# A change to a kernel

A Trainium2 kernel in Tile for eight cores. Each change is traced through the code before it is run; then its result is given, and at the end why.

## The inputs

From the reference program:

~~~python
kernel_name = 'mk_seq_postln_d1_jaxref_r8_513749'
_drawn_inputs = setup_float32
def setup_float32(seed: int=0):
    np.random.seed(seed)
    _w = jnp.asarray
    def _L0_attn_setup():
        import jax, jax.numpy as jnp
        import numpy as np
        import math
        FEATURE_DIM = 128
        NUM_HEADS = 16
        HEAD_SIZE = FEATURE_DIM // NUM_HEADS
        key = jax.random.key(0)
        ks = jax.random.split(key, 5)
        B, T, C = (4, 256, FEATURE_DIM)
        scale = 1.0 / math.sqrt(C)
        x = jax.random.normal(ks[0], (B, T, C), dtype=jnp.float32)
        W_qkv = jax.random.uniform(ks[1], (3 * C, C), jnp.float32, -scale, scale)
        b_qkv = jax.random.uniform(ks[2], (3 * C,), jnp.float32, -scale, scale)
        W_out = jax.random.uniform(ks[3], (C, C), jnp.float32, -scale, scale)
        b_out = jax.random.uniform(ks[4], (C,), jnp.float32, -scale, scale)
        return {'x': x, 'W_qkv': W_qkv, 'b_qkv': b_qkv, 'W_out': W_out, 'b_out': b_out}
    _L0_attn_in = _L0_attn_setup()
    def _L0_ffn_setup():
        import jax, jax.numpy as jnp
        import numpy as np
        NUM_EXPERTS = 8
        TOP_K = 2
        ROUTE_SCALE = 1.0
        DIM = 128
        HID = 128
        B, S = (2, 512)
        key = jax.random.key(0)
        ks = jax.random.split(key, 9)
        sc = 0.05
        return {'x': jax.random.normal(ks[0], (B, S, DIM), dtype=jnp.float32), 'gate_w': jax.random.normal(ks[1], (NUM_EXPERTS, DIM), dtype=jnp.float32) * sc, 'w1': jax.random.normal(ks[2], (NUM_EXPERTS, HID, DIM), dtype=jnp.float32) * sc, 'w2': jax.random.normal(ks[3], (NUM_EXPERTS, DIM, HID), dtype=jnp.float32) * sc, 'w3': jax.random.normal(ks[4], (NUM_EXPERTS, HID, DIM), dtype=jnp.float32) * sc, 'sw1': jax.random.normal(ks[5], (HID, DIM), dtype=jnp.float32) * sc, 'sw2': jax.random.normal(ks[6], (DIM, HID), dtype=jnp.float32) * sc, 'sw3': jax.random.normal(ks[7], (HID, DIM), dtype=jnp.float32) * sc, 'expert_bias': jnp.zeros((NUM_EXPERTS,), dtype=jnp.float32)}
    _L0_ffn_in = _L0_ffn_setup()
    _d = {'L0_attn_x': _L0_attn_in['x'], 'L0_attn_W_qkv': _L0_attn_in['W_qkv'], 'L0_attn_b_qkv': _L0_attn_in['b_qkv'], 'L0_attn_W_out': _L0_attn_in['W_out'], 'L0_attn_b_out': _L0_attn_in['b_out'], 'L0_ffn_gate_w': _L0_ffn_in['gate_w'], 'L0_ffn_w1': _L0_ffn_in['w1'], 'L0_ffn_w2': _L0_ffn_in['w2'], 'L0_ffn_w3': _L0_ffn_in['w3'], 'L0_ffn_sw1': _L0_ffn_in['sw1'], 'L0_ffn_sw2': _L0_ffn_in['sw2'], 'L0_ffn_sw3': _L0_ffn_in['sw3'], 'L0_ffn_expert_bias': _L0_ffn_in['expert_bias']}
    _x0 = _d['L0_attn_x']
    _d['L0_attn_x'] = jax.random.normal(jax.random.fold_in(jax.random.key(0), 1), (32, 256, 128), dtype=_x0.dtype)
    del _x0
    return _d
def setup_float32(seed=0):
    import zlib
    import numpy as np
    out = dict(_drawn_inputs(seed))
    spreads = {'L0_ffn_expert_bias': (0.0, 0.31)}
    factors = {'L0_ffn_gate_w': 2.791}
    for name, (base, spread) in spreads.items():
        noise = np.random.default_rng([zlib.crc32(name.encode()), seed]).standard_normal(out[name].shape)
        drawn = base * np.exp(spread * noise) if base else spread * noise
        out[name] = jnp.asarray(drawn.astype(out[name].dtype))
    for name, factor in factors.items():
        out[name] = (out[name] * factor).astype(out[name].dtype)
    return out
def setup_inputs():
    return {k: jnp.asarray(v).astype(jnp.bfloat16) for k, v in setup_float32(0).items()}
~~~

## The kernel

This version passes the check below.

~~~python
import contextlib
import ml_dtypes
import numpy as np
import concourse.bass as bass
from concourse import mybir
BF = mybir.dt.bfloat16
F32 = mybir.dt.float32
I32 = mybir.dt.int32
U32 = mybir.dt.uint32
ACTF = mybir.ActivationFunctionType
ALU = mybir.AluOpType
NB = 4
T = 256
NH = 16
EPS = 1e-5
GROUPS = [list(range(8))]
SCALE = float(8 ** -0.5)
def input_shard_spec():
    ax = ("core_a", "core_b", "hbm")
    return {
        "L0_attn_x": (ax, None, None),
        "L0_ffn_w1": (ax, None, None),
        "L0_ffn_w2": (ax, None, None),
        "L0_ffn_w3": (ax, None, None),
    }
def kernel(tc, ins, outs):
    nc = tc.nc
    out = outs[0]
    bf = ml_dtypes.bfloat16
    cen_d = nc.inline_tensor((np.eye(128) - 1.0 / 128).astype(bf), name="cen")
    hm = np.zeros((128, 4), np.float32)
    for p in range(128):
        hm[p, (p // 8) % 4] = 1.0
    iot = np.tile(np.arange(8, dtype=np.float32)[None, :], (128, 1))
    cst_d = nc.inline_tensor(np.concatenate([hm, iot], axis=1), name="cst")
    ident_d = nc.inline_tensor(np.eye(128).astype(bf), name="ident")
    es = contextlib.ExitStack()
    const = es.enter_context(tc.sbuf_pool(name="const", bufs=1))
    work = es.enter_context(tc.sbuf_pool(name="work", bufs=2))
    hpool = es.enter_context(tc.sbuf_pool(name="hp", bufs=3))
    ppool = es.enter_context(tc.sbuf_pool(name="pp", bufs=12))
    ps_s = es.enter_context(tc.psum_pool(name="ps_s", bufs=2))
    ps_av = es.enter_context(tc.psum_pool(name="ps_av", bufs=1))
    ps_m = es.enter_context(tc.psum_pool(name="ps_m", bufs=3))
    xv = ins["L0_attn_x"][:, :, :].rearrange("b (p t) c -> p b t c", t=2)
    xn = const.tile([128, NB, 2, 128], BF, name="xn")
    wqkv_n = const.tile([128, 3, 128], BF, name="wqkv_n")
    ident = const.tile([128, 128], BF, name="ident_sb")
    cst = const.tile([128, 12], F32, name="cst_sb")
    bcol = const.tile([128, 3], BF, name="bcol")
    nc.sync.dma_start(out=xn[:, 0], in_=xv[:, 0])
    nc.scalar.dma_start(out=wqkv_n[:], in_=ins["L0_attn_W_qkv"][:, :].rearrange("(a p) c -> p a c", p=128))
    nc.gpsimd.dma_start(out=ident[:], in_=ident_d[:, :])
    nc.gpsimd.dma_start(out=cst[:], in_=cst_d[:, :])
    bv = ins["L0_attn_b_qkv"][:].rearrange("(h t d) -> h d t", t=3, d=8)
    for i in range(3):
        nc.gpsimd.dma_start(out=bcol[:, i:i + 1], in_=bv[:, :, i].unsqueeze(2))
    nc.sync.dma_start(out=xn[:, 1:4], in_=xv[:, 1:4])
    wn = const.tile([128, 3, 2, 128], BF, name="wn")
    for i, n in enumerate(("w1", "w3", "w2")):
        nc.sync.dma_start(out=wn[:, i, 0, :], in_=ins["L0_ffn_" + n][0, :, :])
        nc.sync.dma_start(out=wn[:, i, 1, :], in_=ins["L0_ffn_s" + n][:, :])
    wo_n = const.tile([128, 128], BF, name="wo_n")
    nc.sync.dma_start(out=wo_n[:], in_=ins["L0_attn_W_out"][:, :])
    cen = const.tile([128, 128], BF, name="cen_sb")
    nc.sync.dma_start(out=cen[:], in_=cen_d[:, :])
    gw_n = const.tile([8, 128], BF, name="gw_n")
    nc.sync.dma_start(out=gw_n[:], in_=ins["L0_ffn_gate_w"][:, :])
    bocol = const.tile([128, 1], BF, name="bocol")
    nc.gpsimd.dma_start(out=bocol[:], in_=ins["L0_attn_b_out"][:].unsqueeze(1))
    ebias = const.tile([128, 8], BF, name="ebias")
    nc.gpsimd.dma_start(out=ebias[:], in_=ins["L0_ffn_expert_bias"][:].unsqueeze(0).to_broadcast([128, 8]))
    hmask, iota = cst[:, 0:4], cst[:, 4:12]
    nc.scalar.preload_act_table(ACTF.Exp)
    ones = const.tile([1, 128], BF, name="ones")
    nc.vector.memset(ones[:], 1.0)
    wT = const.tile([128, 3, 16, 8], BF, name="wT")
    xT = const.tile([128, NB, T], BF, name="xT")
    qT = const.tile([128, NB, T], BF, name="qT")
    kT = const.tile([128, NB, T], BF, name="kT")
    kM = const.tile([128, NB, 4, T], BF, name="kM")
    va = const.tile([128, NB, 2, NH, 9], BF, name="va")
    nc.gpsimd.memset(va[:], 1.0)
    wTf = wT[:].rearrange("p t h d -> p t (h d)")
    def transposes(dst_ps, srcs):
        for i, s in enumerate(srcs):
            nc.tensor.transpose(dst_ps[:, i, :], s, ident[:])
    def x_tr(b):
        pt = ps_m.tile([128, 2, 128], BF, name="pxt", tag="m")
        transposes(pt, [xn[:, b, 0, :], xn[:, b, 1, :]])
        nc.vector.tensor_copy(xT[:, b, :], pt[:].rearrange("p a b -> p (a b)"))
    def qk(b, head=False):
        pq = ps_m.tile([128, 2, T], F32, name="pq", tag="m")
        for i in (1, 0):
            nc.tensor.matmul(pq[:, i, :], wTf[:, i, :], xT[:, b, :], start=True, stop=True)
        if head:
            nc.scalar.activation(qT[:, b, :], pq[:, 0, :], ACTF.Identity, bias=bcolf[:, 0:1], scale=1.0)
        nc.vector.tensor_scalar(out=kT[:, b, :], in0=pq[:, 1, :], scalar1=bcolf[:, 1:2], scalar2=None, op0=ALU.add)
        if not head:
            nc.vector.tensor_scalar(out=qT[:, b, :], in0=pq[:, 0, :], scalar1=bcolf[:, 0:1], scalar2=None, op0=ALU.add)
        for j in range(4):
            eng = nc.vector if head else nc.gpsimd
            eng.tensor_scalar(out=kM[:, b, j, :], in0=kT[:, b, :], scalar1=hmask[:, j:j + 1], scalar2=None, op0=ALU.mult)
    def vproj(b):
        pv = ps_m.tile([128, 2, 128], F32, name="pv", tag="m")
        for t in range(2):
            nc.tensor.matmul(pv[:, t, :], xT[:, b, t * 128:(t + 1) * 128], wTf[:, 2, :], start=True, stop=True)
        nc.vector.tensor_copy(va[:, b, :, :, 0:8], pv[:].rearrange("p t (h d) -> p t h d", d=8))
    bcolf = const.tile([128, 3], F32, name="bcolf")
    x_tr(0)
    pw = ps_m.tile([128, 3, 128], BF, name="pw0", tag="m")
    transposes(pw, [wqkv_n[:, i, :] for i in range(3)])
    nc.scalar.copy(wT[:], pw[:].rearrange("p a c -> p (a c)").rearrange("p (h t d) -> p t h d", t=3, d=8))
    nc.vector.tensor_copy(bcolf[:], bcol[:])
    qk(0, head=True)
    wTo = const.tile([128, 3, 2, 128], BF, name="wTo")
    wTa = const.tile([128, 8, 3, 128], BF, name="wTa")
    woT = const.tile([128, 128], BF, name="woT")
    gT = const.tile([128, 8], BF, name="gT")
    brow = const.tile([1, 128], BF, name="brow")
    def weights1():
        for i in range(2):
            pw = ps_m.tile([128, 2, 128], BF, name="pw", tag="m")
            transposes(pw, [wn[:, i, 0, :], wn[:, i, 1, :]])
            nc.vector.tensor_copy(wTo[:, i], pw[:])
        pw = ps_m.tile([128, 3, 128], F32, name="pwc", tag="m")
        for k in range(2):
            nc.tensor.matmul(pw[:, k, :], wn[:, 2, k, :], cen[:], start=True, stop=True)
        nc.tensor.matmul(pw[:, 2, :], wo_n[:], cen[:], start=True, stop=True)
        nc.vector.tensor_copy(wTo[:, 2], pw[:, 0:2, :])
        nc.vector.tensor_copy(woT[:], pw[:, 2, :])
    def weights_gather():
        with tc.collective(replica_groups=GROUPS, shared_outs=[wTa[:]], sems=1) as cc:
            (recv,) = cc.sems
            inc = cc.remote_dma_broadcast_einops(wTa[:], wTc[:], remote_sem=recv, repeat="R p i c -> S p R i c")
            cc.wait_inc(recv, inc, acquire=[wTa[:]])
    wTc = const.tile([128, 3, 128], BF, name="wTc")
    def weights2():
        nc.gpsimd.tensor_copy(wTc[:], wTo[:, :, 0, :])
        pg = ps_m.tile([128, 8], BF, name="pgw", tag="m")
        nc.tensor.transpose(pg[:], gw_n[:], ident[0:8, 0:8])
        nc.vector.tensor_copy(gT[:], pg[:])
        pb = ps_m.tile([1, 128], F32, name="pbr", tag="m")
        nc.tensor.matmul(pb[:], bcol[:, 2:3], woT[:], start=True, stop=False)
        nc.tensor.matmul(pb[:], bocol[:], cen[:], start=False, stop=True)
        nc.vector.tensor_copy(brow[:], pb[:])
    def w_of(i, e):
        return wTa[:, e, i, :] if e < 8 else wTo[:, i, 1, :]
    pavs = {}
    def score_exp(b, s):
        j, i0 = s // 2, 2 * (s % 2)
        sc = ps_s.tile([128, 2, 2, T], F32, name="sc", tag="sc")
        for kt in range(2):
            for ii in range(2):
                i = i0 + ii
                nc.tensor.matmul(sc[:, ii, kt, :], kM[32 * i:32 * i + 32, b, j, kt * 128:(kt + 1) * 128],
                                 qT[32 * i:32 * i + 32, b, :], start=True, stop=True, tile_position=(32 * i, 0))
        pe = ppool.tile([128, 2, 2, T], BF, name="pe")
        nc.scalar.activation(pe[:], sc[:], ACTF.Exp, scale=SCALE)
        return pe
    def av_mm(b, s, pe):
        j, i0 = s // 2, 2 * (s % 2)
        if s == 0:
            pavs[b] = ps_av.tile([128, 2, NH, 9], F32, name="pav", tag="av")
        pav = pavs[b]
        for ii in range(2):
            h = 4 * (i0 + ii) + j
            for qt in range(2):
                for kt in range(2):
                    nc.tensor.matmul(pav[:, qt, h, :], pe[:, ii, kt, qt * 128:(qt + 1) * 128], va[:, b, kt, h, :],
                                     start=(kt == 0), stop=(kt == 1))
    x1 = const.tile([128, 8, 128], BF, name="x1")
    x1T = const.tile([128, NB, T], BF, name="x1T")
    sB = const.tile([128, 8, NB * T], BF, name="sB")
    ys = {}
    def rstd(var, n, eng):
        v = work.tile([128, n], F32, name=f"rv{n}")
        eng.tensor_scalar(out=v[:], in0=var, scalar1=EPS, scalar2=None, op0=ALU.add)
        y = work.tile([128, n], F32, name=f"ry{n}")
        eng.tensor_scalar(out=y[:].bitcast(I32), in0=v[:].bitcast(I32), scalar1=-0.5, scalar2=float(0x5F3759DF),
                          op0=ALU.mult, op1=ALU.add)
        t = work.tile([128, n], F32, name=f"rt{n}")
        for _ in range(3):
            eng.tensor_tensor(out=t[:], in0=y[:], in1=y[:], op=ALU.mult)
            eng.tensor_tensor(out=t[:], in0=t[:], in1=v[:], op=ALU.mult)
            eng.tensor_scalar(out=t[:], in0=t[:], scalar1=-0.5, scalar2=1.5, op0=ALU.mult, op1=ALU.add)
            eng.tensor_tensor(out=y[:], in0=y[:], in1=t[:], op=ALU.mult)
        return y
    def ln_stats(y_ps, n):
        st = work.tile([128, n, 6], F32, name=f"st{n}")
        mv = work.tile([128, n, 2], F32, name=f"mv{n}")
        for t in range(n):
            nc.vector.bn_stats(out=st[:, t, :], in_=y_ps[:, t, :])
            nc.vector.bn_aggr(out=mv[:, t, :], in_=st[:, t, :])
        return mv
    def ln_apply(y_ps, dst, rs, n):
        nc.vector.tensor_tensor(out=dst, in0=y_ps, in1=rs[:].unsqueeze(2).to_broadcast([128, n, 128]), op=ALU.mult)
    def post1(b):
        pav = pavs[b]
        rden = work.tile([128, 2, NH, 1], F32, name="rden")
        nc.vector.reciprocal(rden[:], pav[:, :, :, 8:9])
        av = work.tile([128, 2, NH, 8], BF, name="av")
        nc.vector.tensor_tensor(out=av[:], in0=pav[:, :, :, 0:8], in1=rden[:].to_broadcast([128, 2, NH, 8]), op=ALU.mult)
        pt = ps_m.tile([128, 2, 128], BF, name="pat", tag="m")
        transposes(pt, [av[:, t].rearrange("p h d -> p (h d)") for t in range(2)])
        avT = work.tile([128, 2, 128], BF, name="avT")
        nc.vector.tensor_copy(avT[:], pt[:])
        ys[b] = avT
    def post2(b, eng):
        avT = ys[b]
        py = ps_m.tile([128, 2, 128], F32, name="py", tag="m")
        for t in range(2):
            nc.tensor.matmul(py[:, t, :], xT[:, b, t * 128:(t + 1) * 128], cen[:], start=True, stop=False)
            nc.tensor.matmul(py[:, t, :], ones[:, 0:128], brow[:], start=False, stop=False)
            nc.tensor.matmul(py[:, t, :], avT[:, t, :], woT[:], start=False, stop=True)
        mv = ln_stats(py, 2)
        rs = rstd(mv[:, :, 1], 2, eng)
        ln_apply(py[:], x1[:, 2 * b:2 * b + 2, :], rs, 2)
    def post3(b):
        pt = ps_m.tile([128, 2, 128], BF, name="px1", tag="m")
        transposes(pt, [x1[:, 2 * b + t, :] for t in range(2)])
        nc.vector.tensor_copy(x1T[:, b, :], pt[:].rearrange("p a b -> p (a b)"))
    def routing(b0, nb):
        n = 2 * nb
        pg = ps_m.tile([128, n, 8], F32, name="pg", tag="m")
        for k in range(n):
            nc.tensor.matmul(pg[:, k, :], x1T[:, b0 + k // 2, (k % 2) * 128:(k % 2) * 128 + 128], gT[:], start=True, stop=True)
        sg = work.tile([128, n, 8], F32, name=f"sg{n}")
        nc.scalar.activation(sg[:], pg[:], ACTF.Tanh, scale=0.5)
        nc.vector.tensor_scalar(out=sg[:], in0=sg[:], scalar1=0.5, scalar2=0.5, op0=ALU.mult, op1=ALU.add)
        vb = work.tile([128, n, 8], F32, name=f"vb{n}")
        nc.vector.tensor_tensor(out=vb[:], in0=sg[:], in1=ebias[:].unsqueeze(1).to_broadcast([128, n, 8]), op=ALU.add)
        mx = work.tile([128, n, 8], F32, name=f"mx{n}")
        ix = work.tile([128, n, 8], U32, name=f"ix{n}")
        for t in range(n):
            nc.vector.max(mx[:, t, :], vb[:, t, :])
        for t in range(n):
            nc.vector.max_index(ix[:, t, :], mx[:, t, :], vb[:, t, :])
        mk = work.tile([128, 2, n, 8], F32, name=f"mk{n}")
        for c in range(2):
            nc.vector.tensor_tensor(out=mk[:, c], in0=iota.unsqueeze(1).to_broadcast([128, n, 8]),
                                    in1=ix[:, :, c:c + 1].to_broadcast([128, n, 8]), op=ALU.is_equal)
        nc.vector.tensor_tensor(out=mk[:, 0], in0=mk[:, 0], in1=mk[:, 1], op=ALU.add)
        ss = work.tile([128, n, 8], BF, name=f"ss{n}")
        nc.vector.tensor_tensor(out=ss[:], in0=mk[:, 0], in1=sg[:], op=ALU.mult)
        pst = ps_m.tile([8, n, 128], BF, name="pst", tag="m")
        for t in range(n):
            nc.tensor.transpose(pst[:, t, :], ss[:, t, :], ident[:])
        sT = work.tile([8, n, 128], BF, name=f"sT{n}")
        nc.vector.tensor_copy(sT[:], pst[:])
        for e in range(8):
            nc.sync.dma_start(out=sB[:, e, b0 * T:(b0 + nb) * T],
                              in_=sT[e:e + 1].rearrange("o a b -> o (a b)").unsqueeze(1).to_broadcast([1, 128, nb * T]))
    xs1 = const.tile([128, 8, NB * T], BF, name="xs1")
    xs2 = const.tile([128, 8, NB * T], BF, name="xs2")
    x1Tf = x1T[:].rearrange("p b t -> p (b t)")
    def scale_x(e, c0, n, eng2):
        sl = slice(c0, c0 + n)
        nc.vector.tensor_tensor(out=xs1[:, e, sl], in0=x1Tf[:, sl], in1=sB[:, e, sl], op=ALU.mult)
        eng2.tensor_tensor(out=xs2[:, e, sl], in0=xs1[:, e, sl], in1=sB[:, e, sl], op=ALU.mult)
    def xa(e, sl):
        return xs1[:, e, sl] if e < 8 else x1Tf[:, sl]
    def xb(e, sl):
        return xs2[:, e, sl] if e < 8 else x1Tf[:, sl]
    bs = const.tile([128, 9, 768], BF, name="bs")
    def b_pre(e, c0, n):
        pb = ps_m.tile([128, n], F32, name="pb", tag="m")
        nc.tensor.matmul(pb[:], w_of(1, e), xb(e, slice(c0, c0 + n)), start=True, stop=True)
        nc.vector.tensor_copy(bs[:, e, c0:c0 + n], pb[:])
    ot0 = const.tile([128, 6, 128], BF, name="ot0")
    ot1 = const.tile([128, 2, 128], BF, name="ot1")
    ev0 = const.tile([128, 8, 6, 128], BF, name="ev0")
    ev1 = const.tile([128, 8, 2, 128], BF, name="ev1")
    EORD = [8, 0, 1, 2, 3, 4, 5, 6, 7]
    fill = {k: [] for k in range(40)}
    def add(k, f, *a):
        fill[k].append((f, a))
    add(0, vproj, 0)
    for b in range(1, 4):
        add(2 * b - 2, x_tr, b)
        add(2 * b - 1, qk, b)
        add(2 * b, vproj, b)
    add(7, weights1)
    add(8, weights2)
    add(9, weights_gather)
    for b in range(3):
        add(8 * b + 9, post1, b)
        add(8 * b + 10, post2, b, nc.gpsimd)
        add(8 * b + 13, post3, b)
    add(22, routing, 0, 2)
    for e in range(8):
        add(25 + e // 2, scale_x, e, 0, 512, nc.gpsimd)
    for k, e in enumerate(EORD):
        add(26 + k // 2, b_pre, e, 0, 512)
    add(30, routing, 2, 1)
    pend = None
    for s in range(32):
        pe = score_exp(s // 8, s % 8)
        if pend is not None:
            av_mm(*pend)
        pend = (s // 8, s % 8, pe)
        for f, a in fill[s]:
            f(*a)
    av_mm(*pend)
    post1(3)
    for e in range(8):
        scale_x(e, 512, 256, nc.gpsimd)
    for e in EORD:
        b_pre(e, 512, 256)
    y0 = [ps_m.tile([128, 3, 128], F32, name="y0", tag="m") for _ in range(2)]
    for k, e in enumerate(EORD):
        pa = ps_s.tile([128, 768], F32, name="pa", tag="sc")
        nc.tensor.matmul(pa[:, 0:512], w_of(0, e), xa(e, slice(0, 512)), start=True, stop=True)
        nc.tensor.matmul(pa[:, 512:768], w_of(0, e), xa(e, slice(512, 768)), start=True, stop=True)
        sa = hpool.tile([128, 768], BF, name="sa")
        nc.scalar.activation(sa[:], pa[:], ACTF.Silu)
        hh = hpool.tile([128, 768], BF, name="hh")
        nc.vector.tensor_tensor(out=hh[:], in0=sa[:], in1=bs[:, e, :], op=ALU.mult)
        for t in range(6):
            nc.tensor.matmul(y0[t // 3][:, t % 3, :], hh[:, t * 128:(t + 1) * 128], w_of(2, e),
                             start=(k == 0 and t % 3 == 0), stop=False, skip_group_check=True)
        if k == 0:
            post2(3, nc.vector)
        if k == 2:
            post3(3)
            routing(3, 1)
    for t in range(6):
        nc.tensor.matmul(y0[t // 3][:, t % 3, :], x1Tf[:, t * 128:(t + 1) * 128], cen[:], start=False,
                         stop=(t % 3 == 2), skip_group_check=True)
    for g in range(2):
        mv = ln_stats(y0[g], 3)
        rs = rstd(mv[:, :, 1], 3, nc.gpsimd)
        ln_apply(y0[g][:], ot0[:, 3 * g:3 * g + 3, :], rs, 3)
    with tc.collective(replica_groups=GROUPS, shared_outs=[ev0[:]], sems=1) as cc:
        (recv,) = cc.sems
        inc = cc.remote_dma_broadcast_einops(ev0[:], ot0[:], remote_sem=recv, repeat="R p t c -> S p R t c")
        cc.wait_inc(recv, inc, acquire=[ev0[:]])
    ov = out[:, :, :].rearrange("(r b) (p t) c -> p r b (t c)", r=8, t=2)
    for b in range(3):
        nc.sync.dma_start(out=ov[:, :, b, :], in_=ev0[:, :, 2 * b:2 * b + 2, :].rearrange("p r t c -> p r (t c)"))
    y1 = ps_av.tile([128, 2, 128], F32, name="y1", tag="av")
    sl = slice(768, 1024)
    for k, e in enumerate(EORD):
        if e < 8:
            scale_x(e, 768, 256, nc.vector)
        pa = ps_s.tile([128, 2, 512], F32, name="pa1", tag="sc")
        nc.tensor.matmul(pa[:, 0, 0:256], w_of(0, e), xa(e, sl), start=True, stop=True)
        nc.tensor.matmul(pa[:, 1, 0:256], w_of(1, e), xb(e, sl), start=True, stop=True)
        sa = hpool.tile([128, 256], BF, name="sa1")
        nc.scalar.activation(sa[:], pa[:, 0, 0:256], ACTF.Silu)
        hh = hpool.tile([128, 256], BF, name="hh1")
        nc.vector.tensor_tensor(out=hh[:], in0=pa[:, 1, 0:256], in1=sa[:], op=ALU.mult)
        for t in range(2):
            nc.tensor.matmul(y1[:, t, :], hh[:, t * 128:(t + 1) * 128], w_of(2, e),
                             start=(k == 0 and t == 0), stop=False, skip_group_check=True)
    for t in range(2):
        nc.tensor.matmul(y1[:, t, :], x1Tf[:, 768 + t * 128:768 + (t + 1) * 128], cen[:], start=False,
                         stop=(t == 1), skip_group_check=True)
    mv = ln_stats(y1, 2)
    rs = rstd(mv[:, :, 1], 2, nc.vector)
    ln_apply(y1[:], ot1[:], rs, 2)
    with tc.collective(replica_groups=GROUPS, shared_outs=[ev1[:]], sems=1) as cc:
        (recv,) = cc.sems
        inc = cc.remote_dma_broadcast_einops(ev1[:], ot1[:], remote_sem=recv, repeat="R p t c -> S p R t c")
        cc.wait_inc(recv, inc, acquire=[ev1[:]])
    nc.sync.dma_start(out=ov[:, :, 3, :], in_=ev1[:].rearrange("p r t c -> p r (t c)"))
    es.close()
~~~

## The check

Each version is built for the chip and then run in the instruction-level simulator with its race detector on. The run must end, and the outputs must be finite and agree with the reference within bounds. A version can fail by a data race, a semaphore race, a deadlock, NaN or inf, wrong values, a read of memory that it has not written, or a refusal by the build. The simulator fills memory that was never written with NaN and refuses most reads of bytes that still belong to an earlier tile. Tile gives a tile its slot at its first write; tiles of one tag take their slots in the order in which the code first writes them, while other ready work may be reordered; a deadlock over slots is found when the kernel is built.

## Change 1, to the kernel above

~~~diff
--- before.py
+++ after.py
@@ -33,28 +33,27 @@
         hm[p, (p // 8) % 4] = 1.0
     iot = np.tile(np.arange(8, dtype=np.float32)[None, :], (128, 1))
     cst_d = nc.inline_tensor(np.concatenate([hm, iot], axis=1), name="cst")
-    ident_d = nc.inline_tensor(np.eye(128).astype(bf), name="ident")
     es = contextlib.ExitStack()
     const = es.enter_context(tc.sbuf_pool(name="const", bufs=1))
     work = es.enter_context(tc.sbuf_pool(name="work", bufs=2))
-    hpool = es.enter_context(tc.sbuf_pool(name="hp", bufs=3))
+    hpool = es.enter_context(tc.sbuf_pool(name="hp", bufs=4))
     ppool = es.enter_context(tc.sbuf_pool(name="pp", bufs=12))
-    ps_s = es.enter_context(tc.psum_pool(name="ps_s", bufs=2))
+    ps_s = es.enter_context(tc.psum_pool(name="ps_s", bufs=3))
     ps_av = es.enter_context(tc.psum_pool(name="ps_av", bufs=1))
-    ps_m = es.enter_context(tc.psum_pool(name="ps_m", bufs=3))
+    ps_m = es.enter_context(tc.psum_pool(name="ps_m", bufs=1))
+    ET = mybir.EngineType
+    es.enter_context(tc.manual_schedule(engines={ET.PE, ET.Activation}))
     xv = ins["L0_attn_x"][:, :, :].rearrange("b (p t) c -> p b t c", t=2)
     xn = const.tile([128, NB, 2, 128], BF, name="xn")
     wqkv_n = const.tile([128, 3, 128], BF, name="wqkv_n")
     ident = const.tile([128, 128], BF, name="ident_sb")
     cst = const.tile([128, 12], F32, name="cst_sb")
-    bcol = const.tile([128, 3], BF, name="bcol")
+    bcol = const.tile([128, 2], BF, name="bcol")
+    nc.scalar.dma_start(out=wqkv_n[:], in_=ins["L0_attn_W_qkv"][:, :].rearrange("(a p) c -> p a c", p=128))
     nc.sync.dma_start(out=xn[:, 0], in_=xv[:, 0])
-    nc.scalar.dma_start(out=wqkv_n[:], in_=ins["L0_attn_W_qkv"][:, :].rearrange("(a p) c -> p a c", p=128))
-    nc.gpsimd.dma_start(out=ident[:], in_=ident_d[:, :])
-    nc.gpsimd.dma_start(out=cst[:], in_=cst_d[:, :])
     bv = ins["L0_attn_b_qkv"][:].rearrange("(h t d) -> h d t", t=3, d=8)
-    for i in range(3):
-        nc.gpsimd.dma_start(out=bcol[:, i:i + 1], in_=bv[:, :, i].unsqueeze(2))
+    nc.sync.dma_start(out=bcol[:, 0:1], in_=bv[:, :, 0].unsqueeze(2))
+    nc.sync.dma_start(out=cst[:], in_=cst_d[:, :])
     nc.sync.dma_start(out=xn[:, 1:4], in_=xv[:, 1:4])
     wn = const.tile([128, 3, 2, 128], BF, name="wn")
     for i, n in enumerate(("w1", "w3", "w2")):
@@ -66,6 +65,11 @@
     nc.sync.dma_start(out=cen[:], in_=cen_d[:, :])
     gw_n = const.tile([8, 128], BF, name="gw_n")
     nc.sync.dma_start(out=gw_n[:], in_=ins["L0_ffn_gate_w"][:, :])
+    onesq = const.tile([128, 128], BF, name="onesq")
+    nc.gpsimd.memset(onesq[:], 1.0)
+    nc.gpsimd.affine_select(out=ident[:], in_=onesq[:], pattern=[[1, 128]], compare_op=ALU.is_equal, fill=0.0,
+                            base=0, channel_multiplier=-1)
+    nc.gpsimd.dma_start(out=bcol[:, 1:2], in_=bv[:, :, 2].unsqueeze(2))
     bocol = const.tile([128, 1], BF, name="bocol")
     nc.gpsimd.dma_start(out=bocol[:], in_=ins["L0_attn_b_out"][:].unsqueeze(1))
     ebias = const.tile([128, 8], BF, name="ebias")
@@ -89,40 +93,44 @@
         pt = ps_m.tile([128, 2, 128], BF, name="pxt", tag="m")
         transposes(pt, [xn[:, b, 0, :], xn[:, b, 1, :]])
         nc.vector.tensor_copy(xT[:, b, :], pt[:].rearrange("p a b -> p (a b)"))
-    def qk(b, head=False):
+    def masks(b, src, js):
+        for j in js:
+            nc.vector.tensor_scalar(out=kM[:, b, j, :], in0=src, scalar1=hmask[:, j:j + 1], scalar2=None, op0=ALU.mult)
+    def qk(b):
         pq = ps_m.tile([128, 2, T], F32, name="pq", tag="m")
         for i in (1, 0):
             nc.tensor.matmul(pq[:, i, :], wTf[:, i, :], xT[:, b, :], start=True, stop=True)
-        if head:
-            nc.scalar.activation(qT[:, b, :], pq[:, 0, :], ACTF.Identity, bias=bcolf[:, 0:1], scale=1.0)
-        nc.vector.tensor_scalar(out=kT[:, b, :], in0=pq[:, 1, :], scalar1=bcolf[:, 1:2], scalar2=None, op0=ALU.add)
-        if not head:
-            nc.vector.tensor_scalar(out=qT[:, b, :], in0=pq[:, 0, :], scalar1=bcolf[:, 0:1], scalar2=None, op0=ALU.add)
-        for j in range(4):
-            eng = nc.vector if head else nc.gpsimd
-            eng.tensor_scalar(out=kM[:, b, j, :], in0=kT[:, b, :], scalar1=hmask[:, j:j + 1], scalar2=None, op0=ALU.mult)
+        nc.vector.tensor_copy(kT[:, b, :], pq[:, 1, :])
+        nc.vector.tensor_scalar(out=qT[:, b, :], in0=pq[:, 0, :], scalar1=bqf[:, 0:1], scalar2=None, op0=ALU.add)
+        masks(b, kT[:, b, :], range(4))
     def vproj(b):
         pv = ps_m.tile([128, 2, 128], F32, name="pv", tag="m")
         for t in range(2):
             nc.tensor.matmul(pv[:, t, :], xT[:, b, t * 128:(t + 1) * 128], wTf[:, 2, :], start=True, stop=True)
         nc.vector.tensor_copy(va[:, b, :, :, 0:8], pv[:].rearrange("p t (h d) -> p t h d", d=8))
-    bcolf = const.tile([128, 3], F32, name="bcolf")
+    bqf = const.tile([128, 1], F32, name="bqf")
+    nc.vector.tensor_copy(bqf[:], bcol[:, 0:1])
     x_tr(0)
-    pw = ps_m.tile([128, 3, 128], BF, name="pw0", tag="m")
-    transposes(pw, [wqkv_n[:, i, :] for i in range(3)])
-    nc.scalar.copy(wT[:], pw[:].rearrange("p a c -> p (a c)").rearrange("p (h t d) -> p t h d", t=3, d=8))
-    nc.vector.tensor_copy(bcolf[:], bcol[:])
-    qk(0, head=True)
+    pw0 = ps_s.tile([128, 3, 128], BF, name="pw0", tag="sc")
+    transposes(pw0, [wqkv_n[:, i, :] for i in range(3)])
+    nc.scalar.copy(wT[:], pw0[:].rearrange("p a c -> p (a c)").rearrange("p (h t d) -> p t h d", t=3, d=8))
+    pqh = ps_s.tile([128, 2, 512], F32, name="pqh", tag="sc")
+    for i in (1, 0):
+        nc.tensor.matmul(pqh[:, i, 0:T], wTf[:, i, :], xT[:, 0, :], start=True, stop=True)
+    nc.vector.tensor_copy(kT[:, 0, :], pqh[:, 1, 0:T])
+    nc.scalar.activation(qT[:, 0, :], pqh[:, 0, 0:T], ACTF.Identity, bias=bqf[:, 0:1], scale=1.0)
+    masks(0, kT[:, 0, :], range(4))
     wTo = const.tile([128, 3, 2, 128], BF, name="wTo")
+    wTc = const.tile([128, 3, 128], BF, name="wTc")
     wTa = const.tile([128, 8, 3, 128], BF, name="wTa")
     woT = const.tile([128, 128], BF, name="woT")
     gT = const.tile([128, 8], BF, name="gT")
     brow = const.tile([1, 128], BF, name="brow")
-    def weights1():
-        for i in range(2):
-            pw = ps_m.tile([128, 2, 128], BF, name="pw", tag="m")
-            transposes(pw, [wn[:, i, 0, :], wn[:, i, 1, :]])
-            nc.vector.tensor_copy(wTo[:, i], pw[:])
+    def weights_tr(i):
+        pw = ps_m.tile([128, 2, 128], BF, name="pw", tag="m")
+        transposes(pw, [wn[:, i, 0, :], wn[:, i, 1, :]])
+        nc.vector.tensor_copy(wTo[:, i], pw[:])
+    def weights_mm():
         pw = ps_m.tile([128, 3, 128], F32, name="pwc", tag="m")
         for k in range(2):
             nc.tensor.matmul(pw[:, k, :], wn[:, 2, k, :], cen[:], start=True, stop=True)
@@ -130,41 +138,39 @@
         nc.vector.tensor_copy(wTo[:, 2], pw[:, 0:2, :])
         nc.vector.tensor_copy(woT[:], pw[:, 2, :])
     def weights_gather():
+        nc.gpsimd.tensor_copy(wTc[:], wTo[:, :, 0, :])
         with tc.collective(replica_groups=GROUPS, shared_outs=[wTa[:]], sems=1) as cc:
             (recv,) = cc.sems
             inc = cc.remote_dma_broadcast_einops(wTa[:], wTc[:], remote_sem=recv, repeat="R p i c -> S p R i c")
             cc.wait_inc(recv, inc, acquire=[wTa[:]])
-    wTc = const.tile([128, 3, 128], BF, name="wTc")
-    def weights2():
-        nc.gpsimd.tensor_copy(wTc[:], wTo[:, :, 0, :])
+    def weights_g():
         pg = ps_m.tile([128, 8], BF, name="pgw", tag="m")
         nc.tensor.transpose(pg[:], gw_n[:], ident[0:8, 0:8])
         nc.vector.tensor_copy(gT[:], pg[:])
         pb = ps_m.tile([1, 128], F32, name="pbr", tag="m")
-        nc.tensor.matmul(pb[:], bcol[:, 2:3], woT[:], start=True, stop=False)
+        nc.tensor.matmul(pb[:], bcol[:, 1:2], woT[:], start=True, stop=False)
         nc.tensor.matmul(pb[:], bocol[:], cen[:], start=False, stop=True)
         nc.vector.tensor_copy(brow[:], pb[:])
     def w_of(i, e):
         return wTa[:, e, i, :] if e < 8 else wTo[:, i, 1, :]
     pavs = {}
-    def score_exp(b, s):
-        j, i0 = s // 2, 2 * (s % 2)
-        sc = ps_s.tile([128, 2, 2, T], F32, name="sc", tag="sc")
+    def scores(b, j):
+        tl = [ps_s.tile([128, 2, 2, T], F32, name="sc", tag="sc") for _ in range(2)]
         for kt in range(2):
-            for ii in range(2):
-                i = i0 + ii
-                nc.tensor.matmul(sc[:, ii, kt, :], kM[32 * i:32 * i + 32, b, j, kt * 128:(kt + 1) * 128],
+            for i in range(4):
+                nc.tensor.matmul(tl[i // 2][:, i % 2, kt, :], kM[32 * i:32 * i + 32, b, j, kt * 128:(kt + 1) * 128],
                                  qT[32 * i:32 * i + 32, b, :], start=True, stop=True, tile_position=(32 * i, 0))
+        return tl
+    def expo(sc):
         pe = ppool.tile([128, 2, 2, T], BF, name="pe")
         nc.scalar.activation(pe[:], sc[:], ACTF.Exp, scale=SCALE)
         return pe
-    def av_mm(b, s, pe):
-        j, i0 = s // 2, 2 * (s % 2)
-        if s == 0:
+    def av_mm(b, j, half, pe):
+        if j == 0 and half == 0:
             pavs[b] = ps_av.tile([128, 2, NH, 9], F32, name="pav", tag="av")
         pav = pavs[b]
         for ii in range(2):
-            h = 4 * (i0 + ii) + j
+            h = 4 * (2 * half + ii) + j
             for qt in range(2):
                 for kt in range(2):
                     nc.tensor.matmul(pav[:, qt, h, :], pe[:, ii, kt, qt * 128:(qt + 1) * 128], va[:, b, kt, h, :],
@@ -172,7 +178,7 @@
     x1 = const.tile([128, 8, 128], BF, name="x1")
     x1T = const.tile([128, NB, T], BF, name="x1T")
     sB = const.tile([128, 8, NB * T], BF, name="sB")
-    ys = {}
+    avTs, yss, rss = {}, {}, {}
     def rstd(var, n, eng):
         v = work.tile([128, n], F32, name=f"rv{n}")
         eng.tensor_scalar(out=v[:], in0=var, scalar1=EPS, scalar2=None, op0=ALU.add)
@@ -180,47 +186,64 @@
         eng.tensor_scalar(out=y[:].bitcast(I32), in0=v[:].bitcast(I32), scalar1=-0.5, scalar2=float(0x5F3759DF),
                           op0=ALU.mult, op1=ALU.add)
         t = work.tile([128, n], F32, name=f"rt{n}")
-        for _ in range(3):
+        for _ in range(2):
             eng.tensor_tensor(out=t[:], in0=y[:], in1=y[:], op=ALU.mult)
-            eng.tensor_tensor(out=t[:], in0=t[:], in1=v[:], op=ALU.mult)
-            eng.tensor_scalar(out=t[:], in0=t[:], scalar1=-0.5, scalar2=1.5, op0=ALU.mult, op1=ALU.add)
-            eng.tensor_tensor(out=y[:], in0=y[:], in1=t[:], op=ALU.mult)
+            if eng is nc.vector:
+                eng.scalar_tensor_tensor(out=t[:], in0=t[:], scalar=-0.5, in1=v[:], op0=ALU.mult, op1=ALU.mult)
+                eng.scalar_tensor_tensor(out=y[:], in0=t[:], scalar=1.5, in1=y[:], op0=ALU.add, op1=ALU.mult)
+            else:
+                eng.tensor_tensor(out=t[:], in0=t[:], in1=v[:], op=ALU.mult)
+                eng.tensor_scalar(out=t[:], in0=t[:], scalar1=-0.5, scalar2=1.5, op0=ALU.mult, op1=ALU.add)
+                eng.tensor_tensor(out=y[:], in0=y[:], in1=t[:], op=ALU.mult)
         return y
     def ln_stats(y_ps, n):
         st = work.tile([128, n, 6], F32, name=f"st{n}")
         mv = work.tile([128, n, 2], F32, name=f"mv{n}")
         for t in range(n):
             nc.vector.bn_stats(out=st[:, t, :], in_=y_ps[:, t, :])
+        for t in range(n):
             nc.vector.bn_aggr(out=mv[:, t, :], in_=st[:, t, :])
         return mv
-    def ln_apply(y_ps, dst, rs, n):
-        nc.vector.tensor_tensor(out=dst, in0=y_ps, in1=rs[:].unsqueeze(2).to_broadcast([128, n, 128]), op=ALU.mult)
-    def post1(b):
+    def ln_apply(eng, y, dst, rs, n):
+        eng.tensor_tensor(out=dst, in0=y, in1=rs[:].unsqueeze(2).to_broadcast([128, n, 128]), op=ALU.mult)
+    avs = {}
+    def post0(b):
         pav = pavs[b]
         rden = work.tile([128, 2, NH, 1], F32, name="rden")
         nc.vector.reciprocal(rden[:], pav[:, :, :, 8:9])
         av = work.tile([128, 2, NH, 8], BF, name="av")
         nc.vector.tensor_tensor(out=av[:], in0=pav[:, :, :, 0:8], in1=rden[:].to_broadcast([128, 2, NH, 8]), op=ALU.mult)
+        avs[b] = av
+    def post1(b):
+        av = avs[b]
         pt = ps_m.tile([128, 2, 128], BF, name="pat", tag="m")
         transposes(pt, [av[:, t].rearrange("p h d -> p (h d)") for t in range(2)])
         avT = work.tile([128, 2, 128], BF, name="avT")
         nc.vector.tensor_copy(avT[:], pt[:])
-        ys[b] = avT
-    def post2(b, eng):
-        avT = ys[b]
+        avTs[b] = avT
+    def post2(b, last=False):
+        avT = avTs[b]
         py = ps_m.tile([128, 2, 128], F32, name="py", tag="m")
         for t in range(2):
             nc.tensor.matmul(py[:, t, :], xT[:, b, t * 128:(t + 1) * 128], cen[:], start=True, stop=False)
             nc.tensor.matmul(py[:, t, :], ones[:, 0:128], brow[:], start=False, stop=False)
             nc.tensor.matmul(py[:, t, :], avT[:, t, :], woT[:], start=False, stop=True)
         mv = ln_stats(py, 2)
-        rs = rstd(mv[:, :, 1], 2, eng)
-        ln_apply(py[:], x1[:, 2 * b:2 * b + 2, :], rs, 2)
+        dst = x1[:, 2 * b:2 * b + 2, :]
+        if last:
+            rs = rstd(mv[:, :, 1], 2, nc.vector)
+            ln_apply(nc.vector, py[:], dst, rs, 2)
+        else:
+            yc = work.tile([128, 2, 128], F32, name="yc")
+            nc.vector.tensor_copy(yc[:], py[:])
+            rs = rstd(mv[:, :, 1], 2, nc.gpsimd)
+            ln_apply(nc.gpsimd, yc[:], dst, rs, 2)
     def post3(b):
         pt = ps_m.tile([128, 2, 128], BF, name="px1", tag="m")
         transposes(pt, [x1[:, 2 * b + t, :] for t in range(2)])
         nc.vector.tensor_copy(x1T[:, b, :], pt[:].rearrange("p a b -> p (a b)"))
-    def routing(b0, nb):
+    rt = {}
+    def routing1(b0, nb):
         n = 2 * nb
         pg = ps_m.tile([128, n, 8], F32, name="pg", tag="m")
         for k in range(n):
@@ -243,6 +266,10 @@
         nc.vector.tensor_tensor(out=mk[:, 0], in0=mk[:, 0], in1=mk[:, 1], op=ALU.add)
         ss = work.tile([128, n, 8], BF, name=f"ss{n}")
         nc.vector.tensor_tensor(out=ss[:], in0=mk[:, 0], in1=sg[:], op=ALU.mult)
+        rt[b0] = ss
+    def routing2(b0, nb):
+        n = 2 * nb
+        ss = rt[b0]
         pst = ps_m.tile([8, n, 128], BF, name="pst", tag="m")
         for t in range(n):
             nc.tensor.transpose(pst[:, t, :], ss[:, t, :], ident[:])
@@ -252,116 +279,156 @@
             nc.sync.dma_start(out=sB[:, e, b0 * T:(b0 + nb) * T],
                               in_=sT[e:e + 1].rearrange("o a b -> o (a b)").unsqueeze(1).to_broadcast([1, 128, nb * T]))
     xs1 = const.tile([128, 8, NB * T], BF, name="xs1")
-    xs2 = const.tile([128, 8, NB * T], BF, name="xs2")
     x1Tf = x1T[:].rearrange("p b t -> p (b t)")
-    def scale_x(e, c0, n, eng2):
-        sl = slice(c0, c0 + n)
-        nc.vector.tensor_tensor(out=xs1[:, e, sl], in0=x1Tf[:, sl], in1=sB[:, e, sl], op=ALU.mult)
-        eng2.tensor_tensor(out=xs2[:, e, sl], in0=xs1[:, e, sl], in1=sB[:, e, sl], op=ALU.mult)
+    def scale_x(e, sl, eng):
+        eng.tensor_tensor(out=xs1[:, e, sl], in0=x1Tf[:, sl], in1=sB[:, e, sl], op=ALU.mult)
     def xa(e, sl):
         return xs1[:, e, sl] if e < 8 else x1Tf[:, sl]
-    def xb(e, sl):
-        return xs2[:, e, sl] if e < 8 else x1Tf[:, sl]
-    bs = const.tile([128, 9, 768], BF, name="bs")
-    def b_pre(e, c0, n):
+    bs = const.tile([128, 9, NB * T], BF, name="bs")
+    def b_evac(e, sl, pb):
+        if e < 8:
+            nc.vector.tensor_tensor(out=bs[:, e, sl], in0=pb, in1=sB[:, e, sl], op=ALU.mult)
+        else:
+            nc.vector.tensor_copy(bs[:, e, sl], pb)
+    SA, SBs, SC = slice(0, 512), slice(512, 768), slice(768, 1024)
+    done_b = set()
+    def b_pre(e, sl):
+        n = sl.stop - sl.start
         pb = ps_m.tile([128, n], F32, name="pb", tag="m")
-        nc.tensor.matmul(pb[:], w_of(1, e), xb(e, slice(c0, c0 + n)), start=True, stop=True)
-        nc.vector.tensor_copy(bs[:, e, c0:c0 + n], pb[:])
-    ot0 = const.tile([128, 6, 128], BF, name="ot0")
-    ot1 = const.tile([128, 2, 128], BF, name="ot1")
-    ev0 = const.tile([128, 8, 6, 128], BF, name="ev0")
-    ev1 = const.tile([128, 8, 2, 128], BF, name="ev1")
+        nc.tensor.matmul(pb[:], w_of(1, e), xa(e, sl), start=True, stop=True)
+        b_evac(e, sl, pb[:])
+        done_b.add((e, sl.start))
     EORD = [8, 0, 1, 2, 3, 4, 5, 6, 7]
     fill = {k: [] for k in range(40)}
     def add(k, f, *a):
         fill[k].append((f, a))
     add(0, vproj, 0)
-    for b in range(1, 4):
-        add(2 * b - 2, x_tr, b)
-        add(2 * b - 1, qk, b)
-        add(2 * b, vproj, b)
-    add(7, weights1)
-    add(8, weights2)
-    add(9, weights_gather)
+    add(0, x_tr, 1)
+    add(1, qk, 1)
+    add(1, x_tr, 2)
+    add(2, vproj, 1)
+    add(2, qk, 2)
+    add(2, x_tr, 3)
+    add(3, vproj, 2)
+    add(4, qk, 3)
+    add(5, vproj, 3)
+    add(3, weights_tr, 0)
+    add(3, weights_tr, 1)
+    add(3, weights_mm)
+    add(4, weights_gather)
+    add(5, weights_g)
     for b in range(3):
-        add(8 * b + 9, post1, b)
-        add(8 * b + 10, post2, b, nc.gpsimd)
-        add(8 * b + 13, post3, b)
-    add(22, routing, 0, 2)
+        add(4 * b + 4, post0, b)
+        add(4 * b + 5, post1, b)
+        add(4 * b + 6, post2, b)
+        add(4 * b + 9, post3, b)
+    add(10, routing1, 0, 1)
+    add(12, routing2, 0, 1)
+    add(14, routing1, 1, 1)
+    add(15, routing2, 1, 1)
+    def sc_xs(b):
+        for e in range(8):
+            scale_x(e, slice(b * T, b * T + T), nc.gpsimd)
+    add(13, sc_xs, 0)
+    scs = {0: scores(0, 0)}
+    prev = None
+    for p in range(16):
+        b, j = p // 4, p % 4
+        pe0 = expo(scs[p][0])
+        if prev is not None:
+            av_mm(*prev)
+        for f, a in fill[p]:
+            f(*a)
+        pe1 = expo(scs[p][1])
+        if p < 15:
+            scs[p + 1] = scores((p + 1) // 4, (p + 1) % 4)
+        av_mm(b, j, 0, pe0)
+        prev = (b, j, 1, pe1)
+    av_mm(*prev)
+    post0(3)
+    sc_xs(1)
+    yacc = ps_s.tile([128, 2, 4, 128], F32, name="yacc", tag="sc")
+    yC = None
+    started = set()
+    def unit1(e, sl):
+        n = sl.stop - sl.start
+        tl = ps_s.tile([128, 2, 512], F32, name="un", tag="sc")
+        nc.tensor.matmul(tl[:, 0, 0:n], w_of(0, e), xa(e, sl), start=True, stop=True)
+        sa = hpool.tile([128, n], BF, name=f"sa{n}")
+        nc.scalar.activation(sa[:], tl[:, 0, 0:n], ACTF.Silu)
+        if (e, sl.start) not in done_b:
+            nc.tensor.matmul(tl[:, 1, 0:n], w_of(1, e), xa(e, sl), start=True, stop=True)
+            b_evac(e, sl, tl[:, 1, 0:n])
+        hh = hpool.tile([128, n], BF, name=f"hh{n}")
+        nc.vector.tensor_tensor(out=hh[:], in0=sa[:], in1=bs[:, e, sl], op=ALU.mult)
+        return e, sl, hh
+    def unit2(u, y, key):
+        e, sl, hh = u
+        n = (sl.stop - sl.start) // 128
+        for t in range(n):
+            nc.tensor.matmul(y[:, t, :], hh[:, t * 128:(t + 1) * 128], w_of(2, e),
+                             start=key not in started, stop=False, skip_group_check=True)
+            started.add(key)
+    def resid(sl, y):
+        n = (sl.stop - sl.start) // 128
+        for t in range(n):
+            nc.tensor.matmul(y[:, t, :], x1Tf[:, sl.start + t * 128:sl.start + (t + 1) * 128], cen[:], start=False,
+                             stop=(t == n - 1), skip_group_check=True)
+    ot = const.tile([128, 8, 128], BF, name="ot")
+    ev0 = const.tile([128, 8, 4, 128], BF, name="ev0")
+    ev1 = const.tile([128, 8, 2, 128], BF, name="ev1")
+    ev2 = const.tile([128, 8, 2, 128], BF, name="ev2")
+    ov = out[:, :, :].rearrange("(r b) (p t) c -> p r b (t c)", r=8, t=2)
+    def ln2(y, t0, n, eng):
+        mv = ln_stats(y, n)
+        rs = rstd(mv[:, :, 1], n, eng)
+        ln_apply(nc.vector, y, ot[:, t0:t0 + n, :], rs, n)
+    def send(ev, t0, n):
+        with tc.collective(replica_groups=GROUPS, shared_outs=[ev[:]], sems=1) as cc:
+            (recv,) = cc.sems
+            inc = cc.remote_dma_broadcast_einops(ev[:], ot[:, t0:t0 + n, :], remote_sem=recv, repeat="R p t c -> S p R t c")
+            cc.wait_inc(recv, inc, acquire=[ev[:]])
+        for b in range(n // 2):
+            nc.sync.dma_start(out=ov[:, :, t0 // 2 + b, :], in_=ev[:, :, 2 * b:2 * b + 2, :].rearrange("p r t c -> p r (t c)"))
+    yA, yB = yacc[:, 0], yacc[:, 1, 0:2]
+    chain = {0: [(post3, 2)], 1: [(routing1, 2, 1)], 2: [(post1, 3)], 3: [(post2, 3, True)], 4: [(routing2, 2, 1)], 6: [(post3, 3)],
+             8: [(routing1, 3, 1)], }
+    pu = None
+    for k, e in enumerate(EORD):
+        u = unit1(e, SA)
+        if pu:
+            unit2(pu, yA, "A")
+        pu = u
+        for f, *a in chain.get(k, ()):
+            f(*a)
+    unit2(pu, yA, "A")
+    resid(SA, yA)
+    ln2(yA, 0, 4, nc.gpsimd)
+    send(ev0, 0, 4)
+    routing2(3, 1)
     for e in range(8):
-        add(25 + e // 2, scale_x, e, 0, 512, nc.gpsimd)
+        scale_x(e, SBs, nc.vector)
+    pu = None
     for k, e in enumerate(EORD):
-        add(26 + k // 2, b_pre, e, 0, 512)
-    add(30, routing, 2, 1)
-    pend = None
-    for s in range(32):
-        pe = score_exp(s // 8, s % 8)
-        if pend is not None:
-            av_mm(*pend)
-        pend = (s // 8, s % 8, pe)
-        for f, a in fill[s]:
-            f(*a)
-    av_mm(*pend)
-    post1(3)
+        u = unit1(e, SBs)
+        if pu:
+            unit2(pu, yB, "B")
+        pu = u
+    unit2(pu, yB, "B")
+    resid(SBs, yB)
+    ln2(yB, 4, 2, nc.gpsimd)
+    send(ev1, 4, 2)
     for e in range(8):
-        scale_x(e, 512, 256, nc.gpsimd)
-    for e in EORD:
-        b_pre(e, 512, 256)
-    y0 = [ps_m.tile([128, 3, 128], F32, name="y0", tag="m") for _ in range(2)]
+        scale_x(e, SC, nc.vector)
+    yC = ps_av.tile([128, 2, 128], F32, name="yC", tag="av")
+    pu = None
     for k, e in enumerate(EORD):
-        pa = ps_s.tile([128, 768], F32, name="pa", tag="sc")
-        nc.tensor.matmul(pa[:, 0:512], w_of(0, e), xa(e, slice(0, 512)), start=True, stop=True)
-        nc.tensor.matmul(pa[:, 512:768], w_of(0, e), xa(e, slice(512, 768)), start=True, stop=True)
-        sa = hpool.tile([128, 768], BF, name="sa")
-        nc.scalar.activation(sa[:], pa[:], ACTF.Silu)
-        hh = hpool.tile([128, 768], BF, name="hh")
-        nc.vector.tensor_tensor(out=hh[:], in0=sa[:], in1=bs[:, e, :], op=ALU.mult)
-        for t in range(6):
-            nc.tensor.matmul(y0[t // 3][:, t % 3, :], hh[:, t * 128:(t + 1) * 128], w_of(2, e),
-                             start=(k == 0 and t % 3 == 0), stop=False, skip_group_check=True)
-        if k == 0:
-            post2(3, nc.vector)
-        if k == 2:
-            post3(3)
-            routing(3, 1)
-    for t in range(6):
-        nc.tensor.matmul(y0[t // 3][:, t % 3, :], x1Tf[:, t * 128:(t + 1) * 128], cen[:], start=False,
-                         stop=(t % 3 == 2), skip_group_check=True)
-    for g in range(2):
-        mv = ln_stats(y0[g], 3)
-        rs = rstd(mv[:, :, 1], 3, nc.gpsimd)
-        ln_apply(y0[g][:], ot0[:, 3 * g:3 * g + 3, :], rs, 3)
-    with tc.collective(replica_groups=GROUPS, shared_outs=[ev0[:]], sems=1) as cc:
-        (recv,) = cc.sems
-        inc = cc.remote_dma_broadcast_einops(ev0[:], ot0[:], remote_sem=recv, repeat="R p t c -> S p R t c")
-        cc.wait_inc(recv, inc, acquire=[ev0[:]])
-    ov = out[:, :, :].rearrange("(r b) (p t) c -> p r b (t c)", r=8, t=2)
-    for b in range(3):
-        nc.sync.dma_start(out=ov[:, :, b, :], in_=ev0[:, :, 2 * b:2 * b + 2, :].rearrange("p r t c -> p r (t c)"))
-    y1 = ps_av.tile([128, 2, 128], F32, name="y1", tag="av")
-    sl = slice(768, 1024)
-    for k, e in enumerate(EORD):
-        if e < 8:
-            scale_x(e, 768, 256, nc.vector)
-        pa = ps_s.tile([128, 2, 512], F32, name="pa1", tag="sc")
-        nc.tensor.matmul(pa[:, 0, 0:256], w_of(0, e), xa(e, sl), start=True, stop=True)
-        nc.tensor.matmul(pa[:, 1, 0:256], w_of(1, e), xb(e, sl), start=True, stop=True)
-        sa = hpool.tile([128, 256], BF, name="sa1")
-        nc.scalar.activation(sa[:], pa[:, 0, 0:256], ACTF.Silu)
-        hh = hpool.tile([128, 256], BF, name="hh1")
-        nc.vector.tensor_tensor(out=hh[:], in0=pa[:, 1, 0:256], in1=sa[:], op=ALU.mult)
-        for t in range(2):
-            nc.tensor.matmul(y1[:, t, :], hh[:, t * 128:(t + 1) * 128], w_of(2, e),
-                             start=(k == 0 and t == 0), stop=False, skip_group_check=True)
-    for t in range(2):
-        nc.tensor.matmul(y1[:, t, :], x1Tf[:, 768 + t * 128:768 + (t + 1) * 128], cen[:], start=False,
-                         stop=(t == 1), skip_group_check=True)
-    mv = ln_stats(y1, 2)
-    rs = rstd(mv[:, :, 1], 2, nc.vector)
-    ln_apply(y1[:], ot1[:], rs, 2)
-    with tc.collective(replica_groups=GROUPS, shared_outs=[ev1[:]], sems=1) as cc:
-        (recv,) = cc.sems
-        inc = cc.remote_dma_broadcast_einops(ev1[:], ot1[:], remote_sem=recv, repeat="R p t c -> S p R t c")
-        cc.wait_inc(recv, inc, acquire=[ev1[:]])
-    nc.sync.dma_start(out=ov[:, :, 3, :], in_=ev1[:].rearrange("p r t c -> p r (t c)"))
+        u = unit1(e, SC)
+        if pu:
+            unit2(pu, yC[:], "C")
+        pu = u
+    unit2(pu, yC[:], "C")
+    resid(SC, yC[:])
+    ln2(yC[:], 6, 2, nc.vector)
+    send(ev2, 6, 2)
     es.close()
~~~

### Trace

1. The diff, in order.
- `ident_d` is removed; `ident` is now built on GpSimd from `onesq` by `affine_select`.
- Pools: `hp` 3 to 4, `ps_s` 2 to 3, `ps_m` 3 to 1. `manual_schedule` covers PE and Activation.
- `bcol` becomes [128, 2] (q, v); the k bias is dropped; `bqf` replaces `bcolf`.
- Masks all move to VectorE. The head uses `pw0` and `pqh` in tag "sc".
- Weight helpers are split, and the `wTc` copy moves into `weights_gather`.
- `scores` writes two tiles for four row tiles; `expo` and `av_mm` follow halves.
- `rstd` has two Newton trips; `ln_apply` takes an engine; `post0`, `yc`, `routing1` and `routing2` are split out.
- `xs2` goes; `b_evac` multiplies by `sB`; `bs` grows to 1024 columns.
- The fill schedule is redone. The tail becomes `yacc`, `yC`, `unit1`/`unit2`, `chain` and three sends.

2. PSUM space. "sc" tiles are [128,2,2,256] F32, 4 KiB, two banks; three slots give 6. `pav` is 1152 bytes, one bank. The largest "m" tile is 2 KiB, one bank. The total is 8 of 8 banks, so it fits. SBUF loses `xs2` (16 KiB) and `bs` grows from 13824 to 18432 bytes; `hp` stays at 12 KiB ((2·1024+2·512)·4). No growth needs a sum.

3. Identity. The selected expression is 0 + (−1)·p + j, compared with `is_equal`: kept 1.0 where j = p, fill 0.0 elsewhere. `onesq` is fully memset before it in code, and every transpose comes later. Operands are SBUF, so GpSimd can reach them. Every byte of `ident` has a writer.

4. Biases. Column 0 of `bcol` is `bv[:, :, 0]` (q), column 1 is `bv[:, :, 2]` (v). `weights_g` reads `bcol[:, 1:2]`, the v bias, and `bqf` copies column 0. Does dropping the k bias alter values? q·b_k is the same for all keys of a query, and each query's exponentials are divided by their sum through column 8 of `va`, so it cancels.

5. Row tiles and banks in `scores`. Tile i writes `tl[i // 2][:, i % 2, kt, :]`: i=0 tile 0 bank 0, i=1 tile 0 bank 1, i=2 tile 1 bank 0, i=3 tile 1 bank 1. Do two row tiles meet in one bank? The Trainium skill's PSUM page forbids it at the same time, and within one call of `scores` each row tile has its own bank; kt=0 and kt=1 come from the same row tile. Closed by the index within one call.

6. Slots of "sc". `pw0`, `pqh`, then scores(0) tiles: slots 0, 1, 2, 0. At p=0, PE reaches scores(1) after the fills; its two tiles need `pqh`'s slot and the slot freed by `pe0`. At p=7 the two tiles of scores(8) need the spare slot and that of `scs[7][0]`. ACT order is pe0, the fills' Tanh, pe1; neither exponential waits on the later PE scores. At p=10, Tanh waits on `pg`, which PE issues before scores(11), and `pg` waits on `post3(0)` from p=9. No cycle.

7. Tag "m" with one slot. Does any function keep one tile while writing another? `weights_g` copies `pgw` to `gT` before writing `pbr`; `post2` holds only `py`; `weights_mm` only `pwc`; `routing2` only `pst`. The old pair `y0` is gone. Each release needs VectorE or ACT work that depends only on earlier PE work.

8. Schedule of data. qk(1) at 1, vproj(1) at 2, scores for b=1 issued at p=3. qk(3) at 4, vproj(3) at 5, needed from p=11 and 12. `weights_mm` at 3 precedes `weights_g` at 5, which is queued ahead of post1(0), and post2(0) at 6 reads `brow`. post3(0) 9, routing1(0) 10, routing2(0) 12, sc_xs(0) 13; post3(1) 13, routing1(1) 14, routing2(1) 15, sc_xs(1) after the loop.
The entry `add(17, post3, 2)` never runs since p stops at 15; is `x1T` of batch 2 left unwritten? `chain[0]` holds `(post3, 2)`, before routing1(2) at chain 1 and SBs. Batch 3: post0 after the loop, post1 at 2, post2 at 3, post3 at 6, routing1 at 8, routing2 after the first send, before SC. All written.

9. `pav` slot. At p=4, `av_mm(*prev)` finishes b=0, the fill runs post0(0), then `av_mm(1, 0, 0)` first writes the new tile. post0 reads everything needed into `av`. `yC` follows post0(3). It closes there.

10. Tail accumulators. `yacc` is 4 KiB: `yA` fills its first bank, `yB` half of its second. On `unit2(8)` with key "A", t=0 has start True; `started.add` makes t=1,2,3 False. Their bits were cleared by t=0, so they overwrite; later experts add. Starting "B" clears only the second bank, by the PSUM page's zero region. `yC` has its own bank. PE order is fixed in code, so the start comes first.

11. Tail slots. First writes: un(8), un(0), then `yacc`, then un(1). un(1) waits for un(8)'s Silu and `b_evac`; un(2) for un(0). Two slots rotate while `yacc` stays. unit2 of the prior expert waits on `hh`, whose inputs come from already issued matmuls. Even k=3 with post2(3) in between only delays. In `un`, Silu reads bank 0 while PE writes bank 1: different banks.

12. Values. `b_pre` is never called, so `done_b` is empty and unit1 always computes b: sB·(w3·(x·sB)) equals the former w3·(x·sB·sB). For e=8 it copies. `bs[:, e, sl]` is written before `hh` reads it. VectorE takes one PSUM input there.

13. `rstd`: vector form (t·−0.5)·v, then (t+1.5)·y, equals the four-step form. Two trips from an error near 3 % give about 1e-5, below bf16. GpSimd `ln_apply` reads `yc` in SBUF, never `py`; the tail's `ln_apply` is on VectorE.

14. Sends. `ot` columns 0:4, 4:6, 6:8 are disjoint, each with its own `ev` tile and semaphore. Outputs: t0=0 gives b=0,1; 4 gives 2; 6 gives 3. All four batches are stored. A core's send depends on nothing that a peer does later.

15. Weighing. The riskiest access is the two-tile score write with three "sc" slots under fixed PE and ACT order, closed by pe0 and pe1 coming before the scores that need their slots. Residual doubt is how the builder treats collectives under `manual_schedule`, which the printed lines do not show. No fault was found; a pass is forecast.

Verdict before the run: it passes the check (chance of passing: 83 in 100).

### Result

The version passed the check.

## Why change 1 passed

A near version read memory that it had not written, or went out of bounds:

~~~text
concourse.bass_interp.WorkerFailure: Worker process crashed during simulation: 1 (exit code 1), 2 (exit code 1), 3 (exit code 1), 4 (exit code 1), 5 (exit code 1), 6 (exit code 1), 7 (exit code 1), 8 (exit code 1)
Worker 1 raised RuntimeError: Attempt to read data for sbuf tensor x1T_185 (id: 33) accessed memory that's uninitialized
(The other workers' errors are in this exception's `raised`, and on stderr.)
~~~

From that version to this one:

~~~diff
--- before.py
+++ after.py
@@ -392,5 +392,5 @@
             nc.sync.dma_start(out=ov[:, :, t0 // 2 + b, :], in_=ev[:, :, 2 * b:2 * b + 2, :].rearrange("p r t c -> p r (t c)"))
     yA, yB = yacc[:, 0], yacc[:, 1, 0:2]
-    chain = {2: [(post1, 3)], 3: [(post2, 3, True)], 6: [(post3, 3), (routing1, 2, 1)], 7: [(routing2, 2, 1)],
+    chain = {0: [(post3, 2)], 1: [(routing1, 2, 1)], 2: [(post1, 3)], 3: [(post2, 3, True)], 4: [(routing2, 2, 1)], 6: [(post3, 3)],
              8: [(routing1, 3, 1)], }
     pu = None
~~~

The weakest place is batch 2's slice of `x1T`. Its only writer is `post3(2)`, and `add(4 * b + 9, post3, b)` files that under `fill[17]`. The loop is `for p in range(16)`, so `fill[17]` is never run; batches 0 and 1 fall at 9 and 13 and do run.

The entry `0: [(post3, 2)]` in `chain` supplies the missing call. At k=0 it transposes `x1[:, 4:6, :]`, which `post2(2)` at p=14 has set, and copies into `x1T[:, 2, :]`. Then `routing1(2, 1)` at k=1 reads it, and `scale_x(e, SBs, nc.vector)`, `unit1(8, SBs)` and `resid(SBs, yB)` follow later.

The near version's `chain` has no `(post3, 2)`. There `routing1(2, 1)` sits at k=6, the first reader of that slice, and its matmul on `x1T[:, b0 + k // 2, ...]` is the likely instruction behind "sbuf tensor x1T_185 ... accessed memory that's uninitialized"; the message names the tensor but not the reader. Batch 3's slice is written by `post3(3)` at k=6 in both versions, ahead of its first reader, `routing1(3, 1)` at k=8.

The deciding rule, that most reads of never-written bytes are refused, this one of `x1T` among them, comes from the stated check and the message; that the fill entry is dead comes from the code.

On a chip. No chip run of this version is shown, and a pass in the simulator leaves that open.

The trace in hindsight. The forecast was right, and step 8 decided it: it asked whether `add(17, post3, 2)` ever runs, found that p stops at 15, and closed it with `chain[0]`. The near version, which lacks this entry, failed on an uninitialized read of `x1T`, which agrees with that step. Recounted: fill indices 9, 13 and 17; PSUM 6+1+1 = 8 banks; `hp` 3072·4 = 12288 bytes; `bs` 18432 bytes; slot order 0, 1, 2, 0 in "sc". Step 15 left open how the builder treats collectives under `manual_schedule`; the passing run settles that doubt for the build and the simulator only. It also ranked the score slots above the `x1T` slice as the riskiest access.

To carry over. When work is filed in a table by step number and the loop over steps is shortened, compute every entry's index against the new trip count, and for each entry past the end find another call that writes the same bytes before their first read.
